# A change to a kernel

A Trainium2 kernel in raw Bass. Each change is traced through the code before it is run; then its result is given, and at the end why.

## The inputs

The reference program's inputs, by name, type and shape:

~~~text
x: float32 [8, 128, 128]
ctx_1024: float32 [8, 128, 128]
fside_BxSxS2_0: float32 [8, 128, 128]
mask_1x1xSxS2_ic1: int32 [1, 1, 128, 128]
mask_1x1xSxS2_ik0: int32 [1, 1, 128, 128]
L0_attn_gamma: float32 [128]
L0_attn_beta: float32 [128]
L0_attn_w_qkv: float32 [384, 128]
L0_xattn_Wk: float32 [128, 128]
L0_xattn_bk: float32 [128]
L0_xattn_Wv: float32 [128, 128]
L0_xattn_bv: float32 [128]
L0_xattn_Wo: float32 [128, 128]
L0_xattn_bo: float32 [128]
L0_xattn_gammas: float32 [16, 1, 1]
L0_ffn_w1: float32 [512, 128]
L0_ffn_b1: float32 [512]
L0_ffn_w2: float32 [128, 512]
L0_ffn_b2: float32 [128]
L1_attn_Wq: float32 [128, 1024]
L1_attn_Wk: float32 [128, 1024]
L1_attn_Wv: float32 [128, 1024]
L1_attn_W_pre_th: float32 [16, 16]
L1_attn_W_post_th: float32 [16, 16]
L1_attn_mem_k: float32 [16, 4, 64]
L1_attn_mem_v: float32 [16, 4, 64]
L1_attn_head_scale_params: float32 [1, 16, 1, 1]
L1_attn_Wg: float32 [128, 1024]
L1_attn_bg: float32 [1024]
L1_attn_Wo: float32 [1024, 128]
L1_xattn_Wq: float32 [128, 128]
L1_xattn_bq: float32 [128]
L1_xattn_Wk: float32 [128, 128]
L1_xattn_bk: float32 [128]
L1_xattn_Wv: float32 [128, 128]
L1_xattn_bv: float32 [128]
L1_xattn_Wo: float32 [128, 128]
L1_xattn_bo: float32 [128]
L1_ffn_attn_mask: bool [512, 512]
L1_ffn_Wg: float32 [128, 16]
L1_ffn_Wq: float32 [16, 128, 64]
L1_ffn_bq: float32 [16, 64]
L1_ffn_Wkv: float32 [16, 128, 128]
L1_ffn_bkv: float32 [16, 128]
L1_ffn_Wo: float32 [16, 64, 128]
L1_ffn_bo: float32 [128]
L1_ffn_ln_g: float32 [128]
L1_ffn_ln_b: float32 [128]
L2_attn_in_w: float32 [128, 512]
L2_attn_in_b: float32 [512]
L2_attn_conv_w: float32 [4, 1, 256]
L2_attn_conv_b: float32 [256]
L2_attn_A: float32 [256, 16]
L2_attn_Dp: float32 [256]
L2_attn_B_w: float32 [256, 16]
L2_attn_B_b: float32 [16]
L2_attn_C_w: float32 [256, 16]
L2_attn_C_b: float32 [16]
L2_attn_dt_w: float32 [256, 256]
L2_attn_dt_b: float32 [256]
L2_attn_out_w: float32 [256, 128]
L2_attn_out_b: float32 [128]
L2_xattn_w_q: float32 [128, 128]
L2_xattn_b_q: float32 [128]
L2_xattn_w_k: float32 [128, 128]
L2_xattn_b_k: float32 [128]
L2_xattn_w_v: float32 [128, 128]
L2_xattn_b_v: float32 [128]
L2_xattn_w_o: float32 [128, 128]
L2_xattn_b_o: float32 [128]
L2_ffn_w_gate: float32 [384, 128]
L2_ffn_w_up: float32 [384, 128]
L2_ffn_w_down: float32 [128, 384]
L3_attn_Wq: float32 [128, 128]
L3_attn_bq: float32 [128]
L3_attn_Wk: float32 [128, 128]
L3_attn_bk: float32 [128]
L3_attn_Wv: float32 [128, 128]
L3_attn_bv: float32 [128]
L3_attn_Wo: float32 [128, 128]
L3_attn_bo: float32 [128]
L3_xattn_Wq: float32 [128, 128]
L3_xattn_bq: float32 [128]
L3_xattn_Wk: float32 [128, 128]
L3_xattn_bk: float32 [128]
L3_xattn_Wv: float32 [128, 128]
L3_xattn_bv: float32 [128]
L3_xattn_Wo: float32 [128, 128]
L3_xattn_bo: float32 [128]
L3_xattn_prefix_k: float32 [16, 10, 8]
L3_xattn_prefix_v: float32 [16, 10, 8]
L3_ffn_Ws1: float32 [128, 64]
L3_ffn_Ws2: float32 [64, 128]
L3_ffn_W1: float32 [8, 128, 64]
L3_ffn_W2: float32 [8, 64, 128]
L3_ffn_Wr: float32 [128, 8]
~~~

## The kernel

This version passes the check below. Parts that the changes do not touch are left out, as marked.

~~~python
from contextlib import ExitStack
import numpy as np
import concourse.bass as bass
from concourse import mybir
F32, BF16, F16, F8, I32 = (mybir.dt.float32, mybir.dt.bfloat16, mybir.dt.float16,
                           mybir.dt.float8e4, mybir.dt.int32)
ALU = mybir.AluOpType
ACT = mybir.ActivationFunctionType
AX = mybir.AxisListType
LAYERS = 12
CLEAR_BEFORE = (2, 5, 8)
B, S, D = 8, 128, 128
H, DH = 16, 8
HH = 4
HALF = 8
# ... lines 16 to 25 left out
def after(eng, sem, count):
    if not isinstance(count, int) or count > 0:
        eng.wait_ge(sem, count)
class Scope:
# ... lines 30 to 36 left out
    def sb(self, name, shape, dt=F32):
        return self.stack.enter_context(self.nc.sbuf_tensor(f"{self.name}_{name}", shape, dt))
    def ps(self, name, shape, dt=F32):
        return self.stack.enter_context(self.nc.psum_tensor(f"{self.name}_{name}", shape, dt))
    def sem(self, name):
        sem = self.nc.alloc_semaphore(f"{self.name}_{name}")
        Scope.sems.append(sem)
        return sem
def clear_semaphores(nc):
    nc.clear_and_free_semaphores(Scope.sems)
    Scope.sems.clear()
    nc.all_engine_barrier()
def inverse_root(pool, cm, var, out, eps_set, out_set, count):
    n = out.shape[1]
    pool.tensor_tensor(out, var, cm.eps[:, 0:n], ALU.add).then_inc(eps_set, 1)
# ... lines 52 to 55 left out
def bcast_mid(ap, n):
    return ap.unsqueeze(1).broadcast_to([ap.shape[0], n, ap.shape[1]])
def bcast_last(ap, n):
    return ap.unsqueeze(2).broadcast_to([ap.shape[0], ap.shape[1], n])
COLS = {
    "const": [("ident", 128), ("head4", 4), ("head16", 16), ("pre_head", 8), ("cos", 128), ("sin", 128),
              ("causal", 128), ("apart", 128), ("not_first", 1), ("minus_half", 8), ("eps", 8),
              ("sel32", 32)],
    "l0a": [("l0a_wq", 128), ("l0a_wk", 128), ("l0a_wv", 128), ("l0a_gamma", 1), ("l0a_beta", 1)],
    "l0x": [("l0x_wq", 128), ("l0x_wk", 128), ("l0x_wv", 128), ("l0x_wo", 128), ("l0x_bq", 1), ("l0x_bk", 1),
            ("l0x_bv", 1), ("l0x_bo", 128), ("gammas", 16)],
    "l1x": [(f"l1x_{n}", 128) for n in ("wq", "wk", "wv", "wo")] + [("l1x_bq", 1), ("l1x_bk", 1), ("l1x_bv", 1), ("l1x_bo", 128)],
    "l2x": [(f"l2x_{n}", 128) for n in ("wq", "wk", "wv", "wo")] + [("l2x_bq", 1), ("l2x_bk", 1), ("l2x_bv", 1), ("l2x_bo", 128)],
# ... lines 69 to 75 stand in the diff
            ("l2a_bc_w", 64), ("l2a_bc_b", 1), ("l2a_A", 32), ("l2a_Dp", 2), ("l2a_out_w", 256)],
# ... lines 77 to 84 stand in the diff
    for seg, items in COLS.items():
        first = n
        for name, k in items:
            at[name] = (n, k)
            n += k
        spans[seg] = (first, n)
    rows, m = {}, 0
    for name, k in ROWS:
        rows[name] = (m, k)
        m += k
    return at, spans, n, rows, m
class LayerNorm:
    def __init__(self, sc):
# ... lines 98 to 101 left out
        self.xn = sc.sb("ln_xn", [128, D])
# ... lines 103 to 109 left out
        self.xT_set = sc.sem("ln_xT_set")
        self.x_stored = sc.sem("ln_x_stored")
    def dve_stats(self, dve, nc, cm, y, b):
        after(dve, self.xn_set, b)
        nc.vector.tensor_tensor(self.r[:], y, cm.x[:, b, :], ALU.add).then_inc(self.y_read, 1)
        dve.wait_ge(self.y_read, b + 1)
        nc.vector.bn_stats(self.stats[:], self.r[:]).then_inc(self.step, 1)
        cm.stand_alone(dve)
        dve.wait_ge(self.step, b + 1)
        nc.vector.bn_aggr(self.mv[:], self.stats[:]).then_inc(self.var_set, 1)
    def dve_scale(self, dve, nc, cm, b):
        dve.wait_ge(self.rstd_set, b + 1)
        after(dve, self.xT_mm, b)
        after(dve, self.x_stored, b)
        nc.vector.tensor_scalar(self.xn[:], self.r[:], self.mv[:, 0:1], self.rstd[:], ALU.subtract,
                                ALU.mult).then_inc(self.xn_set, 1)
    def pe_transpose(self, nc, pe, cm, out, b):
        pe.wait_ge(self.xn_set, b + 1)
        after(pe, self.xT_set, b)
        nc.tensor.transpose(out, self.xn[:], cm.ident).then_inc(self.xT_mm, 1)
    def act_copy(self, act, nc, cm, out, b):
        act.wait_ge(self.xT_mm, b + 1)
        nc.scalar.activation(cm.xT[:, b, :], out, ACT.Copy).then_inc(self.xT_set, 1)
    def pool_store(self, pool, cm, b):
        pool.wait_ge(self.var_set, b + 1)
        inverse_root(pool, cm, self.mv[:, 1:2], self.rstd[:], self.eps_set, self.rstd_set, b + 1)
        pool.wait_ge(self.xn_set, b + 1)
        pool.tensor_copy(cm.x[:, b, :], self.xn[:]).then_inc(self.x_stored, 1)
def residual_norm(nc, cm, name, y, nT_ps):
    PART = B // 2
    with Scope(nc, name) as sc:
        r = sc.sb("r", [128, B, D])
        stats, mv, rstd = sc.sb("stats", [128, B, 6]), sc.sb("mv", [128, B, 2]), sc.sb("rstd", [128, B])
        r_set, stats_set, mv_set, eps_set, rstd_set, xn_set, xT_mm, xT_set = (
            sc.sem(n) for n in ("r_set", "stats_set", "mv_set", "eps_set", "rstd_set", "xn_set", "xT_mm", "xT_set"))
        halves = [slice(0, PART), slice(PART, B)]
        with nc.Block() as block:
            @block.vector
            def _(dve):
                for n, half in enumerate(halves):
                    nc.vector.tensor_tensor(r[:, half, :], y[:, half, :], cm.x[:, half, :], ALU.add).then_inc(r_set, 1)
# ... lines 151 to 156 left out
                for n, half in enumerate(halves):
                    dve.wait_ge(rstd_set, n + 1)
                    for b in range(half.start, half.stop):
                        nc.vector.tensor_scalar(cm.x[:, b, :], r[:, b, :], mv[:, b, 0:1], rstd[:, b:b + 1],
                                                ALU.subtract, ALU.mult).then_inc(xn_set, 1)
            @block.gpsimd
            def _(pool):
                for n, half in enumerate(halves):
                    pool.wait_ge(mv_set, PART * (n + 1))
                    inverse_root(pool, cm, mv[:, half, 1], rstd[:, half], eps_set, rstd_set, n + 1)
            @block.tensor
            def _(pe):
                for b in range(B):
                    pe.wait_ge(xn_set, b + 1)
                    nc.tensor.transpose(nT_ps[:, b, :], cm.x[:, b, :], cm.ident).then_inc(xT_mm, 1)
            @block.scalar
            def _(act):
# ... lines 174 to 180 stand in the diff
    scale = DH ** -0.5
    w = lambda n: cm.col(f"{name}_{n}")
    r = lambda n: cm.row(f"{name}_{n}")
    with Scope(nc, name) as sc:
        bankA, bankB, bankC, bankD = (sc.ps(f"bank{c}", [128, 512]) for c in "ABCD")
        scores = sc.ps("scores", [128, 2, HALF, S])
        qk_ps = bankA[:].rearrange("p (n t) -> p n t", n=4)
        v_ps, y_ps = bankC[:, 0:D], bankC[:, D:2 * D]
        oT_ps, nT_ps = bankD[:, 0:D], bankD[:, D:2 * D]
        sums_ps = bankB[:].rearrange("p (g t) -> p g t", g=HH)
        sums_q = bankB[:].rearrange("p (h e) -> p h e", e=32)
        q = sc.sb("q", [128, S])
        km = sc.sb("km", [128, HH, S])
        vsrc = sc.sb("vsrc", [128, S])
        v = sc.sb("v", [128, H, 32])
        mx = sc.sb("mx", [128, 2, HALF])
        W = S + 1 if distance else S
        prob_wide = sc.sb("prob", [128, 2, HALF, W])
        prob = prob_wide[:, :, :, 0:S]
        probT = sc.sb("probT", [128, 2, HALF, S])
        rz = sc.sb("rz", [128, H])
        sums = sc.sb("sums", [128, HH, S])
        o = sc.sb("o", [128, D])
        oT = sc.sb("oT", [128, D])
        ln = LayerNorm(sc)
        if rope:
            turned = sc.sb("turned", [128, 2, S])
        if prefix:
            pre_ps = bankA[:, 0:HALF * PRE].rearrange("p (h m) -> p h m", m=PRE)
            preT_ps = bankD[0:HALF * PRE, 2 * D:2 * D + S]
            kpre = sc.sb("kpre", [128, H, PRE])
            vpre = sc.sb("vpre", [HALF * PRE, 2, HALF, 32])
            mpre = sc.sb("mpre", [128, 2, HALF])
            ppre = sc.sb("ppre", [128, 2, HALF, PRE])
            ppreT = sc.sb("ppreT", [128, 2, S])
# ... lines 216 to 222 left out
        consts_set, zero_set = sc.sem("consts_set"), sc.sem("zero_set")
        vsrc_set = sc.sem("vsrc_set")
        qk_mm = sc.sem("qk_mm")
        qk_set = sc.sem("qk_set")
        v_mm, v_set = sc.sem("v_mm"), sc.sem("v_set")
        scores_mm = sc.sem("scores_mm")
        max_set, diff_set, prob_set = sc.sem("max_set"), sc.sem("diff_set"), sc.sem("prob_set")
        probT_mm, probT_set = sc.sem("probT_mm"), sc.sem("probT_set")
        o_mm, recip_set, o_set = sc.sem("o_mm"), sc.sem("recip_set"), sc.sem("o_set")
        sums_set, sums_mm = sc.sem("sums_set"), sc.sem("sums_mm")
        oT_mm, oT_set, y_mm = sc.sem("oT_mm"), sc.sem("oT_set"), sc.sem("y_mm")
        skip_set = sc.sem("skip_set")
        turn_set = sc.sem("turn_set")
        preT_mm, preT_set = sc.sem("preT_mm"), sc.sem("preT_set")
        dist_dve, dist_act = sc.sem("dist_dve"), sc.sem("dist_act")
        (first_set, left_set, product_set, zsum_set, inverse_set, root_set, zroot_set, coef_set, exponent_set,
         effect_set, scaled_set, max2_set, second_set) = (sc.sem(n) if distance else None for n in (
             "first_set", "left_set", "product_set", "zsum_set", "inverse_set", "root_set", "zroot_set", "coef_set",
             "exponent_set", "effect_set", "scaled_set", "max2_set", "second_set"))
        ahead_mm, aheadT_mm, aheadT_set = (sc.sem(n) if distance else None for n in
                                           ("ahead_mm", "aheadT_mm", "aheadT_set"))
        bias_mask = cm.masks[mask] if mask else None
        with nc.Block() as block:
            @block.gpsimd
            def _(pool):
                if kv == "ctx":
                    pool.wait_ge(cm.ctx_loaded, 16)
                pool.memset(v[:], 0.0).then_inc(zero_set, 1)
                pool.wait_ge(zero_set, 1)
                pool.memset(v[:, :, DH:DH + 1], 1.0).then_inc(consts_set, 1)
                pool.tensor_copy(vsrc[:], kvT[:, 0, :]).then_inc(vsrc_set, 1)
                if project:
                    cm.need(pool, name)
                    pool.tensor_tensor(cm.x[:], cm.x[:], bcast_mid(w("bo"), B), ALU.add).then_inc(skip_set, 1)
                with pool.Fori(1, B) as b:
                    pool.wait_ge(v_mm, b)
                    pool.tensor_copy(vsrc[:], kvT[:, b, :]).then_inc(vsrc_set, 1)
# ... lines 260 to 262 left out
            def _(pe):
                cm.need(pe, name)
                if kv == "ctx":
                    pe.wait_ge(cm.ctx_loaded, 16)
                def project_qk(b):
# ... lines 268 to 270 left out
                    last = nc.tensor.matmul(qk_ps[:, 0, :], w("wq"), xT[:, b, :], start=True, stop=True)
                    last = nc.tensor.matmul(qk_ps[:, 1, :], w("wk"), kvT[:, b, :], start=True, stop=True)
                    if rope:
                        nc.tensor.matmul(qk_ps[:, 2, :], w("wq2"), xT[:, b, :], start=True, stop=True)
                        last = nc.tensor.matmul(qk_ps[:, 3, :], w("wk2"), kvT[:, b, :], start=True, stop=True)
                    last.then_inc(qk_mm, 1)
                def project_v(b):
# ... lines 278 to 280 left out
                    mm = nc.tensor.matmul(v_ps, vsrc[:], w("wv"), start=True, stop=not prefix)
                    if prefix:
                        mm = nc.tensor.matmul(v_ps, cm.ones_row, r("bv"), start=False, stop=True)
                    mm.then_inc(v_mm, 1)
                def score(b, half):
                    pe.wait_ge(qk_set, b + 1)
# ... lines 287 to 289 left out
                    bank = lambda g: scores[:, half, HH * (g % 2):HH * (g % 2) + HH, :]
# ... lines 291 to 296 left out
                    for g in pair:
                        rows = slice(32 * g, 32 * g + 32)
# ... lines 299 to 308 left out
                def transpose_probs(b, half):
                    pe.wait_ge(prob_set, 2 * b + half + 1)
                    for h in range(HALF):
                        mm = nc.tensor.transpose(scores[:, half, h, :], prob[:, half, h, :], cm.ident)
                        if distance and h == HH - 1:
                            mm.then_inc(aheadT_mm, 1)
                    mm.then_inc(probT_mm, 1)
# ... lines 316 to 323 left out
                def weigh(b, half):
# ... lines 325 to 343 left out
                def transpose_sums(b):
                    pe.wait_ge(sums_set, b + 1)
                    for g in range(HH):
                        mm = nc.tensor.transpose(bankB[:, g * 128:(g + 1) * 128], sums[:, g, :], cm.ident)
                    mm.then_inc(sums_mm, 1)
                def transpose_out(b, more_prefix):
                    pe.wait_ge(o_set, b + 1)
                    after(pe, ln.xT_set, b)
                    if prefix:
                        pe.wait_ge(preT_set, 2 * b + 2 + more_prefix)
                    nc.tensor.transpose(oT_ps, o[:], cm.ident).then_inc(oT_mm, 1)
                def project_out(b, more_v):
                    pe.wait_ge(oT_set, b + 1)
                    pe.wait_ge(v_set, b + 1 + more_v)
                    after(pe, ln.y_read, b)
                    nc.tensor.matmul(y_ps, oT[:], w("wo"), start=True, stop=True).then_inc(y_mm, 1)
# ... lines 360 to 409 left out
                def copy_v(b):
                    act.wait_ge(v_mm, b + 1)
                    after(act, o_mm, 2 * b)
                    nc.scalar.activation(v[:, :, 0:DH], v_ps.rearrange("p (h e) -> p h e", e=DH),
                                         ACT.Copy).then_inc(v_set, 1)
# ... lines 415 to 430 left out
                def exponential(b, half):
                    act.wait_ge(second_set if distance else diff_set, 2 * b + half + 1)
                    if prefix:
                        nc.scalar.activation(ppre[:, half, :, :], ppre[:, half, :, :], ACT.Exp, scale=scale)
                    nc.scalar.activation(prob[:, half, :, :], prob[:, half, :, :], ACT.Exp,
                                         scale=scale).then_inc(prob_set, 1)
                def copy_sums(b):
                    act.wait_ge(o_mm, 2 * b + 2)
                    after(act, sums_mm, b)
                    nc.scalar.activation(sums[:], sums_ps, ACT.Copy).then_inc(sums_set, 1)
# ... lines 441 to 504 left out
                    nc.vector.tensor_tensor(kpre[:], bcast_mid(w("pk"), H), bcast_last(cm.col("head16"), PRE),
                                            ALU.mult).then_inc(consts_set, 1)
# ... lines 507 to 553 left out
                        nc.vector.tensor_tensor(km[:], bcast_mid(k_flat[:], HH), bcast_last(cm.col("head4"), S),
                                                ALU.mult).then_inc(qk_set, 1)
                        return
                    if bias:
                        nc.vector.tensor_scalar(q[:], qk_ps[:, 0, :], w("bq"), None, ALU.add)
# ... lines 559 to 669 left out
                    sc_k = sc.sb("k_flat", [128, S])
# ... lines 671 to 679 left out
        y_ps, nT_ps, b2_ps = sc.ps("y_ps", [128, B, D]), sc.ps("nT_ps", [128, B, S]), sc.ps("b2_ps", [128, 512])
# ... lines 681 to 686 left out
        h_mm, h_set, y_mm, y_set = sc.sem("h_mm"), sc.sem("h_set"), sc.sem("y_mm"), sc.sem("y_set")
# ... lines 688 to 691 left out
                nc.vector.tensor_copy(b2h[:], cm.row("l0f_b2")).then_inc(set_up, 1)
# ... lines 693 to 727 left out
EXPERTS, EF = 8, 64
# ... lines 729 to 735 left out
        y_ps, nT_ps = sc.ps("y_ps", [128, B, D]), sc.ps("nT_ps", [128, B, S])
# ... lines 737 to 746 left out
        rows = lambda c: slice(0, 128 if c < CH3 else EF)
# ... lines 748 to 852 left out
        y_ps, nT_ps = (proj_ps[:, n:n + 2, :].rearrange("p n (b d) -> p (n b) d", d=D) for n in (0, 2))
# ... lines 854 to 961 left out
DI, CH, ST = 256, 2, 16
# ... lines 963 to 981 left out
        zeroed, mm = sc.sem("zeroed"), sc.sem("mm")
# ... lines 983 to 994 left out
            def _(pool):
                pool.memset(xz[:], 0.0).then_inc(zeroed, 1)
                pool.memset(decay[:], 0.0).then_inc(zeroed, 1)
# ... lines 998 to 1071 left out
                    nc.tensor.matmul(y_ps, cm.ones_row, cm.row("l2a_out_b"), start=False,
                                     stop=True)
# ... lines 1074 to 1208 left out
        gb_ps, nT_ps = sc.ps("gb_ps", [128, 512]), sc.ps("nT_ps", [128, B, S])
# ... lines 1210 to 1216 left out
            def _(pool):
                cm.need(pool, "const")
                pool.wait_ge(mv_set, B)
                inverse_root(pool, cm, mv[:, :, 1], rstd[:], eps_set, rstd_set, 1)
            @block.tensor
            def _(pe):
                nc.tensor.matmul(gb_ps[:, 0:2 * D], cm.ones_row, cm.row("l1f_ln"), start=True,
                                 stop=True).then_inc(gb_mm, 1)
# ... lines 1225 to 1245 left out
J = S + MEM
TOPK = 64
QK_SCALE = 10.0
TCH = H * E1 // 128
ROWS_K = 16
# ... lines 1251 to 1258 left out
        rows = sc.sb("rows", [128, S, J])
# ... lines 1260 to 1266 left out
        v_ps = t_ps
        kT_ps = d_ps[:].rearrange("p a n -> p (a n)")
        wq, wk, wv = (sc.sb(n, [128, H * E1]) for n in ("wq", "wk", "wv"))
# ... lines 1270 to 1286 left out
            def _(sp):
                for t, name, sem in ((wq, "l1a_wq", wq_in), (wk, "l1a_wk", wk_in), (wv, "l1a_wv", wv_in)):
                    sp.dma_start(t[:], cm.A[name]).then_inc(sem, 16)
                with sp.Fori(0, B) as b:
                    sp.wait_ge(dots_act, 3 * b + 3)
                    sp.wait_ge(dots_dve, 3 * b + 3)
                    sp.dma_start(scores_dram[b].rearrange("g i j -> i g j"), dots[:]).then_inc(stored, 16)
                sp.wait_ge(stored, 16 * B)
            @block.gpsimd
            def _(pool):
                cm.need(pool, "const")
                pool.wait_ge(mem_dve, 2)
                pool.tensor_tensor(mem_norm[:], mem_norm[:], cm.minus_half[0:32, 0:2], ALU.pow).then_inc(mem_inv, 1)
# ... lines 1300 to 1440 left out
        pre, post = sc.sb("pre", [128, 128]), sc.sb("post", [128, 128])
        score, weight = sc.sb("score", [128, 2, ROWS_K * J]), sc.sb("weight", [128, 2, ROWS_K * J])
# ... lines 1443 to 1460 left out
            def _(sp):
                for k in ORDER_K:
                    r = slice(ROWS_K * k, ROWS_K * (k + 1))
                    sp.dma_start(rows[:, r, :], scores_dram.rearrange("b g i j -> (b g) i j")[:, r, :]) \
                        .then_inc(loaded_rows[k], 16)
                sp.wait_ge(mem_set, BLOCKS_K)
                sp.dma_start(mem_dram, mem_w[:]).then_inc(mem_stored, 16)
                sp.wait_ge(mem_stored, 16)
# ... lines 1469 to 1632 left out
def mixed_output(nc, cm, mem_dram, rows, v_all):
    with Scope(nc, "l1o") as sc:
        o_ps = [sc.ps(f"o_ps{n}", [128, 1024]) for n in range(2)]
        g_ps = sc.ps("g_ps", [128, 1024])
        y_ps, nT_ps = sc.ps("y_ps", [128, 512]), sc.ps("nT_ps", [128, 512])
        ln = LayerNorm(sc)
        wg, wo = sc.sb("wg", [128, H * E1]), sc.sb("wo", [128, TCH, D])
# ... lines 1640 to 1643 left out
        (w_in, mem_in, wo_set, g_mm, g_add, g_set, o_mm, og_set, y_mm) = (sc.sem(n) for n in names)
        flat = lambda z: z[:].rearrange("p c t -> p (c t)")
        chunk = lambda z, c: z[:, c * 128:(c + 1) * 128]
        with nc.Block() as block:
            @block.sync
            def _(sp):
                for t, name in ((wg, "l1a_wg"), (wo, "l1a_wo"), (mem_v, "l1a_mv")):
                    sp.dma_start(t[:], cm.A[name]).then_inc(w_in, 16)
                sp.dma_start(mem_w[:], mem_dram.rearrange("(b h) m i -> (h m) b i", b=B)).then_inc(mem_in, 16)
            @block.gpsimd
            def _(pool):
                with pool.Fori(0, B) as b:
                    ln.pool_store(pool, cm, b)
            @block.tensor
            def _(pe):
# ... lines 1659 to 1677 left out
                for b in range(B + 1):
                    if b < B:
# ... lines 1680 to 1685 left out
                        for h in range(H):
                            at = E1 * (h % 2)
                            mm = nc.tensor.matmul(chunk(o_ps[b % 2], h // 2)[at:at + E1, :],
                                                  v_all[:, b, h * E1:(h + 1) * E1], rows[:, :, b * H + h],
                                                  start=False, stop=True, skip_group_check=True,
                                                  tile_position=(0, at))
# ... lines 1692 to 1700 left out
            def _(act):
                for b in range(B):
                    act.wait_ge(g_add, b + 1)
                    nc.scalar.activation(flat(gate), flat(gate), ACT.Sigmoid).then_inc(g_set, 1)
                    if b >= 2:
                        ln.act_copy(act, nc, cm, nT_ps[:, 0:D], b - 2)
                for p in (B - 2, B - 1):
                    ln.act_copy(act, nc, cm, nT_ps[:, 0:D], p)
            @block.vector
            def _(dve):
                dve.wait_ge(w_in, 48)
                nc.vector.tensor_tensor(wo[:], wo[:], bcast_last(cm.col("l1a_hs"), D), ALU.mult).then_inc(wo_set, 1)
                def bias(b):
# ... lines 1714 to 1719 left out
                for b in range(B + 1):
                    if b < B:
                        dve.wait_ge(g_set, b + 1)
                        dve.wait_ge(o_mm, b + 1)
                        if b:
                            dve.wait_ge(y_mm, b)
# ... lines 1726 to 1728 left out
                    if b:
                        dve.wait_ge(y_mm, b)
                        ln.dve_stats(dve, nc, cm, y_ps[:, 0:D], b - 1)
                        ln.dve_scale(dve, nc, cm, b - 1)
def load_and_norm(nc, cm, load, set_masks):
    with Scope(nc, "ln_in") as sc:
# ... lines 1735 to 1739 left out
        with nc.Block() as block:
            @block.sync
            def _(sp):
                load(sp)
            @block.vector
            def _(dve):
# ... lines 1746 to 1752 left out
                for b in range(B):
                    nc.vector.tensor_scalar(xh[:, b, :], cm.x[:, b, :], mv[:, b, 0:1], rstd[:, b:b + 1],
                                            ALU.subtract, ALU.mult).then_inc(xh_set, 1)
                set_masks(dve)
            @block.gpsimd
            def _(pool):
                cm.need(pool, "const")
                pool.wait_ge(mv_set, B)
                inverse_root(pool, cm, mv[:, :, 1], rstd[:], eps_set, rstd_set, 1)
            @block.tensor
            def _(pe):
                cm.need(pe, "const")
                for b in range(B):
                    pe.wait_ge(xh_set, b + 1)
                    nc.tensor.transpose(xhT[:, b // 2, b % 2 * S:(b % 2 + 1) * S], xh[:, b, :],
                                        cm.ident).then_inc(xhT_mm, 1)
            @block.scalar
            def _(act):
                cm.need(act, "l0a")
                for b in range(0, B, 2):
                    act.wait_ge(xhT_mm, b + 2)
                    nc.scalar.activation(cm.xnT[:, b:b + 2, :], xhT[:, b // 2, 0:2 * S], ACT.Identity,
                                         scale=cm.col("l0a_gamma"), bias=cm.col("l0a_beta")).then_inc(xnT_set, 1)
def program(nc, A, out):
    at, spans, n_cols, rows, n_rows = offsets()
    with ExitStack() as ctx:
        sb = lambda name, shape, dt=F32: ctx.enter_context(nc.sbuf_tensor(name, shape, dt))
        sem = lambda name: ctx.enter_context(nc.semaphore(name))
        cm = Common()
        cm.A = A
        pack, row_pack = sb("pack", [128, n_cols]), sb("row_pack", [1, n_rows])
        cm.x, cm.xT, ctxT = (sb(n, [128, B, S]) for n in ("x_tok", "xT", "ctxT"))
# ... lines 1785 to 1787 left out
        ident_bf = sb("ident_bf", [128, 128], BF16)
        cm.ctxT, cm.pdiff, cm.ident_bf = ctxT, pdiff[:], ident_bf
        cm.col = lambda name: pack[:, at[name][0]:at[name][0] + at[name][1]]
        cm.row = lambda name: row_pack[:, rows[name][0]:rows[name][0] + rows[name][1]]
        cm.ident, cm.minus_half, cm.eps = cm.col("ident"), cm.col("minus_half"), cm.col("eps")
        cm.gammas = cm.col("gammas")
        cm.ones_row = cm.row("ones")
        cm.masks = {"causal": mask_f[:, 0, :], "ic1": mask_f[:, 1, :], "ik0": mask_f[:, 2, :]}
        cm.x_loaded, out_stored, masks_set = sem("x_loaded"), sem("out_stored"), sem("masks_set")
        masks_loaded, rows_loaded = sem("masks_loaded"), sem("rows_loaded")
        ctx_loaded, pdiff_loaded = sem("ctx_loaded"), sem("pdiff_loaded")
        cm.ctx_loaded, cm.pdiff_loaded = ctx_loaded, pdiff_loaded
        loaded = {seg: sem(f"loaded_{seg}") for seg in spans}
        def need(eng, seg):
            eng.wait_ge(loaded[seg], 16)
        def stand_alone(eng):
            eng.wait_ge(cm.x_loaded, 16)
        cm.need, cm.stand_alone = need, stand_alone
        def load(sp):
# ... lines 1807 to 1812 left out
            sp.dma_start(mask_i[:], A["masks"].rearrange("n i j -> i n j")).then_inc(masks_loaded, 16)
            sp.dma_start(row_pack[:], A["row_pack"]).then_inc(rows_loaded, 16)
            sp.dma_start(ctxT[:], A["ctxT"].rearrange("b d t -> d b t")).then_inc(ctx_loaded, 16)
# ... lines 1816 to 1820 left out
        def set_masks(dve):
            cm.need(dve, "const")
            dve.wait_ge(masks_loaded, 16)
            nc.vector.tensor_copy(ident_bf[:], cm.ident).then_inc(masks_set, 1)
            nc.vector.tensor_scalar(mask_f[:, 0, :], cm.col("causal"), NEG, None, ALU.mult).then_inc(masks_set, 1)
            nc.vector.tensor_scalar(mask_f[:, 1:3, :], mask_i[:], 0, NEG, ALU.is_equal,
                                    ALU.mult).then_inc(masks_set, 1)
            dve.wait_ge(rows_loaded, 16)
        Scope.sems.clear()
        with Scope(nc, "l0") as sc:
            cm.xnT = sc.sb("xnT", [128, B, S])
            load_and_norm(nc, cm, load, set_masks)
            attention(nc, cm, "l0a", mask="causal", project=False, src="xn")
        for layer in range(1, LAYERS):
# ... lines 1835 to 1841 stand in the diff
                mixed_attention(nc, cm)
            if layer == 4:
                attention(nc, cm, "l1x", kv="ctx", bias=True, mask="ik0")
            if layer == 5:
                chosen_tokens_ffn(nc, cm)
            if layer == 6:
                state_space(nc, cm)
            if layer == 7:
                attention(nc, cm, "l2x", kv="ctx", bias=True)
# ... lines 1851 to 1860 left out
            def _(sp):
                sp.dma_start(out.rearrange("b t d -> t b d"), cm.x[:]).then_inc(out_stored, 16)
                sp.wait_ge(out_stored, 16)
def layout(I):
    f = np.float32
    p = np.arange(128)
    at, spans, n_cols, rows, n_rows = offsets()
    freq = 1.0 / 10000.0 ** (np.arange(0, DH, 2, dtype=f) / DH)
    angle = freq.astype(f)[(p % DH) // 2][:, None] * np.arange(S, dtype=f)[None, :]
    c = {
# ... lines 1871 to 1880 left out
        "minus_half": np.full((128, 8), -0.5, f),
        "sel32": (p[:, None] % 32 == np.arange(32)).astype(f),
    }
    w = np.asarray(I["L0_attn_w_qkv"])
    c |= {"l0a_wq": w[0:128].T, "l0a_wk": w[128:256].T, "l0a_wv": w[256:384].T,
          "l0a_gamma": I["L0_attn_gamma"][:, None], "l0a_beta": I["L0_attn_beta"][:, None]}
    r = {"ones": np.ones((1, 128), f)}
    def plain(name, full, wq, wk, wv, wo, bq, bk, bv, bo, turn):
        t = (lambda a: a.T) if turn else (lambda a: a)
        for key, n in (("wq", wq), ("wk", wk), ("wv", wv), ("wo", wo)):
# ... lines 1891 to 1900 stand in the diff
    plain("l1x", "L1_xattn", "Wq", "Wk", "Wv", "Wo", "bq", "bk", "bv", "bo", True)
    plain("l2x", "L2_xattn", "w_q", "w_k", "w_v", "w_o", "b_q", "b_k", "b_v", "b_o", True)
    plain("l3a", "L3_attn", "Wq", "Wk", "Wv", "Wo", "bq", "bk", "bv", "bo", False)
    for n in ("q", "k"):
        c[f"l3a_w{n}2"] = c[f"l3a_w{n}"][:, p ^ 1]
        c[f"l3a_b{n}2"] = c[f"l3a_b{n}"][p ^ 1]
    plain("l3x", "L3_xattn", "Wq", "Wk", "Wv", "Wo", "bq", "bk", "bv", "bo", False)
    c["l3x_pk"] = np.asarray(I["L3_xattn_prefix_k"]).transpose(0, 2, 1).reshape(128, PRE)
    pv = np.asarray(I["L3_xattn_prefix_v"]).reshape(2, HALF * PRE, DH)
    for half in range(2):
# ... lines 1911 to 1916 stand in the diff
        pack[0:c[name].shape[0], a:a + k] = c[name].reshape(c[name].shape[0], k)
    row_pack = np.zeros((1, n_rows), f)
    for name, (a, k) in rows.items():
        row_pack[:, a:a + k] = r[name]
    mem_v = np.zeros((H, MEM, H, E1), f)
    for h in range(H):
        mem_v[h, :, h, :] = np.asarray(I["L1_attn_mem_v"])[h]
    return {"l1a_wq": np.asarray(I["L1_attn_Wq"]), "l1a_wk": np.asarray(I["L1_attn_Wk"]),
            "l1a_wv": np.asarray(I["L1_attn_Wv"]), "l1a_wg": np.asarray(I["L1_attn_Wg"]),
# ... lines 1926 to 1973 left out
~~~

## The check

Each version is built for the chip and then run in the instruction-level simulator with its race detector on. The run must end, and the outputs must be finite and agree with the reference within bounds. A version can fail by a data race, a semaphore race, a deadlock, NaN or inf, wrong values, a read of memory that it has not written, or a refusal by the build. The simulator fills memory that was never written with NaN and refuses most reads of bytes that still belong to an earlier tile. The race detector takes semaphore waits and drains, with what follows from them, as order. Queue order serves between TensorE's matmuls and transposes, except in the row-tile case below; on another engine it does not order a compute instruction's write after an earlier compute instruction's read, whatever the distance. It also counts as data races, when nothing orders them, two engines on one PSUM bank and 32-partition quadrant, reads included; two matmuls from different row tiles of one tiling mode into one bank and quadrant; and two Pool instructions in which different Q7 cores both read or both write the same 16 partitions, the cores being counted from each operand's start partition. A wait on an engine's compute instruction covers its earlier compute instructions. Most reads of SBUF or PSUM bytes last written under another tensor's name are refused, padding included.

## Change 1, to the kernel above

~~~diff
--- before.py
+++ after.py
@@ -69,7 +69,8 @@
     "l3a": [(f"l3a_{n}", 128) for n in ("wq", "wk", "wv", "wo", "wq2", "wk2")]
            + [(f"l3a_{n}", 1) for n in ("bq", "bk", "bq2", "bk2", "bv")] + [("l3a_bo", 128)],
     "l3x": [(f"l3x_{n}", 128) for n in ("wq", "wk", "wv", "wo")]
-           + [("l3x_bq", 1), ("l3x_bk", 1), ("l3x_bo", 128), ("l3x_pk", 10), ("l3x_pv0", 32), ("l3x_pv1", 32)],
+           + [("l3x_bq", 1), ("l3x_bk", 1), ("l3x_bo", 128), ("l3x_pk", 10), ("l3x_pv0", 32), ("l3x_pv1", 32),
+              ("l3x_bv", 1), ("l3x_bv0", 32), ("l3x_bv1", 32)],
     "l0f": [("l0f_w1", 512), ("l0f_w2", 512), ("l0f_b1", 4)],
     "l1a": [("l1a_pre", 128), ("l1a_post", 128), ("same_batch", 128), ("l1a_hs", 8), ("l1a_bg", 8), ("l1a_mk", 128)],
     "l2a": [("l2a_in_w", 512), ("l2a_in_b", 4), ("l2a_conv", 10), ("l2a_dt_w", 512), ("l2a_dt_b", 2),
@@ -77,8 +78,7 @@
     "l2f": [("l2f_w", 1152)],
     "l3f": [("l3f_w1", 512), ("l3f_ws1r", 72), ("l3f_w2", 512), ("l3f_ws2", 128)],
 }
-ROWS = [("l0f_b2", 128), ("l2a_out_b", 128), ("l1f_ln", 256), ("ones", 128),
-        ("l3x_bv", 128)]
+ROWS = [("l0f_b2", 128), ("l2a_out_b", 128), ("l1f_ln", 256), ("ones", 128)]
 PRE = 10
 def offsets():
     at, spans, n = {}, {}, 0
@@ -174,7 +174,345 @@
                 for n, half in enumerate(halves):
                     act.wait_ge(xT_mm, PART * (n + 1))
                     nc.scalar.activation(cm.xT[:, half, :], nT_ps[:, half, :], ACT.Copy).then_inc(xT_set, 1)
-def attention(nc, cm, name, kv="x", bias=False, mask=None, project=True, rope=False,
+def attention(nc, cm, name, kv="x", bias=False, mask=None, project=True, rope=False, prefix=False, src="x"):
+    xT = cm.xnT if src == "xn" else cm.xT
+    kvT = cm.ctxT if kv == "ctx" else xT
+    scale = DH ** -0.5
+    steps = 5 if prefix else 4
+    w = lambda n: cm.col(f"{name}_{n}")
+    with Scope(nc, name) as sc:
+        qk_bank, sums_bank, row_bank, turn_bank = (sc.ps(n, [128, 512]) for n in ("qk_ps", "sums_ps", "row_ps", "turn_ps"))
+        scores = sc.ps("scores", [128, 2, HALF, S])
+        qk_ps = qk_bank[:].rearrange("p (n t) -> p n t", n=4)
+        sums_ps = sums_bank[:].rearrange("p (g t) -> p g t", g=HH)
+        sums_q = sums_bank[:].rearrange("p (h e) -> p h e", e=32)
+        v_ps, y_ps, oT_ps, nT_ps = (row_bank[:, n * D:(n + 1) * D] for n in range(4))
+        turn_ps = turn_bank[:].rearrange("p (h t) -> p h t", h=HH)
+        q = [sc.sb(f"q{n}", [128, S]) for n in range(2)]
+        km = [sc.sb(f"km{n}", [128, HH, S]) for n in range(2)]
+        v = [sc.sb(f"v{n}", [128, H, 32]) for n in range(2)]
+        prob = [sc.sb(f"prob{n}", [128, 2, HALF, S]) for n in range(2)]
+        probT = [sc.sb(f"probT{n}", [128, 2, HALF, S]) for n in range(2)]
+        mx = sc.sb("mx", [128, 2, HALF])
+        rz = sc.sb("rz", [128, H])
+        sums = sc.sb("sums", [128, HH, S])
+        o = sc.sb("o", [128, D])
+        oT = sc.sb("oT", [128, D])
+        ln = LayerNorm(sc)
+        if rope:
+            turned = sc.sb("turned", [128, 2, S])
+            k_flat = sc.sb("k_flat", [128, S])
+        if prefix:
+            pre_ps = qk_bank[:, 2 * S:2 * S + H * PRE].rearrange("p (h m) -> p h m", m=PRE)
+            kpre = sc.sb("kpre", [128, H, PRE])
+            vown = sc.sb("vown", [HALF * PRE, 2, 32])
+            vpre = sc.sb("vpre", [HALF * PRE, 2, HALF, 32])
+            pre = sc.sb("pre", [128, H, PRE])
+            mpre = sc.sb("mpre", [128, H])
+            ppre = [sc.sb(f"ppre{n}", [128, 2, HALF, PRE]) for n in range(2)]
+            ppreT = [sc.sb(f"ppreT{n}", [HALF * PRE, 2, S]) for n in range(2)]
+        (zero_set, consts_set, skip_set, qk_mm, qk_set, turn_set, v_mm, v_set, scores_mm, max_set, diff_set, prob_set,
+         turn_mm, turn_copied, weigh_mm, sums_set, sums_mm, recip_set, o_set, oT_mm, oT_set, y_mm) = (
+            sc.sem(n) for n in ("zero_set", "consts_set", "skip_set", "qk_mm", "qk_set", "turn_set", "v_mm", "v_set",
+                                "scores_mm", "max_set", "diff_set", "prob_set", "turn_mm", "turn_copied", "weigh_mm",
+                                "sums_set", "sums_mm", "recip_set", "o_set", "oT_mm", "oT_set", "y_mm"))
+        if prefix:
+            vown_set, pre_mm, pre_copied, pre_max, pre_diff, pre_set = (
+                sc.sem(n) for n in ("vown_set", "pre_mm", "pre_copied", "pre_max", "pre_diff", "pre_set"))
+        bias_mask = cm.masks[mask] if mask else None
+        inside = lambda b: 0 <= b < B
+        def turn(b, half, part):
+            if half and prefix:
+                return steps * b + 3 + part
+            return steps * b + 2 * half + part
+        pre_turn = lambda b: steps * b + 2
+        with nc.Block() as block:
+            @block.gpsimd
+            def _(pool):
+                for n in range(2):
+                    pool.memset(v[n][:], 0.0).then_inc(zero_set, 1)
+                for n in range(2):
+                    pool.wait_ge(zero_set, n + 1)
+                    pool.memset(v[n][:, :, DH:DH + 1], 1.0).then_inc(consts_set, 1)
+                if project:
+                    cm.need(pool, name)
+                    pool.tensor_tensor(cm.x[:], cm.x[:], bcast_mid(w("bo"), B), ALU.add).then_inc(skip_set, 1)
+                for b in range(B):
+                    ln.pool_store(pool, cm, b)
+            @block.tensor
+            def _(pe):
+                cm.need(pe, name)
+                if kv == "ctx":
+                    pe.wait_ge(cm.ctx_loaded, 16)
+                def project_qk(b):
+                    after(pe, qk_set, b)
+                    if prefix:
+                        after(pe, pre_copied, b - 1)
+                    nc.tensor.matmul(qk_ps[:, 0, :], w("wq"), xT[:, b, :], start=True, stop=True)
+                    mm = nc.tensor.matmul(qk_ps[:, 1, :], w("wk"), kvT[:, b, :], start=True, stop=True)
+                    if rope:
+                        nc.tensor.matmul(qk_ps[:, 2, :], w("wq2"), xT[:, b, :], start=True, stop=True)
+                        mm = nc.tensor.matmul(qk_ps[:, 3, :], w("wk2"), kvT[:, b, :], start=True, stop=True)
+                    mm.then_inc(qk_mm, 1)
+                def score(b):
+                    pe.wait_ge(qk_set, b + 1)
+                    after(pe, diff_set, 2 * b)
+                    bank = lambda g: scores[:, g // 2, HH * (g % 2):HH * (g % 2) + HH, :]
+                    if bias_mask is not None:
+                        for g in range(HH):
+                            nc.tensor.matmul(bank(g), cm.ident_bf[:], bcast_mid(bias_mask, HH), start=True, stop=False)
+                    for g in range(HH):
+                        rows = slice(32 * g, 32 * g + 32)
+                        mm = nc.tensor.matmul(bank(g), q[b % 2][rows, :], km[b % 2][rows, :, :],
+                                              start=bias_mask is None, stop=True)
+                        if g % 2:
+                            mm.then_inc(scores_mm, 1)
+                def score_prefix(b):
+                    if prefix:
+                        pe.wait_ge(consts_set, 5)
+                        pe.wait_ge(qk_set, min(b + 2, B))
+                        nc.tensor.matmul(pre_ps, q[b % 2][:], kpre[:], start=True, stop=True).then_inc(pre_mm, 1)
+                def transpose_probs(b, half, part):
+                    pe.wait_ge(prob_set, 2 * b + half + 1)
+                    after(pe, turn_copied, turn(b, half, part))
+                    for n in range(HH):
+                        mm = nc.tensor.transpose(turn_ps[:, n, :], prob[b % 2][:, half, HH * part + n, :], cm.ident)
+                    mm.then_inc(turn_mm, 1)
+                def transpose_prefix(b):
+                    if prefix:
+                        pe.wait_ge(pre_set, b + 1)
+                        pe.wait_ge(turn_copied, pre_turn(b))
+                        for half in range(2):
+                            mm = nc.tensor.transpose(turn_ps[0:HALF * PRE, half, :],
+                                                     ppre[b % 2][:, half, :, :].rearrange("p h m -> p (h m)"), cm.ident)
+                        mm.then_inc(turn_mm, 1)
+                def project_v(b):
+                    after(pe, ln.xT_set, b - 2)
+                    nc.tensor.matmul(v_ps, kvT[:, b, :], w("wv"), start=True, stop=True).then_inc(v_mm, 1)
+                def weigh(b, half):
+                    if half == 0:
+                        pe.wait_ge(v_set, b + 1)
+                        after(pe, o_set, b)
+                    pe.wait_ge(turn_copied, turn(b, half, 1) + 1)
+                    if prefix:
+                        pe.wait_ge(turn_copied, pre_turn(b) + 1)
+                        for g in range(2):
+                            nc.tensor.matmul(sums_ps[:, 2 * half + g, :],
+                                             vpre[:, half, HH * g:HH * g + HH, :].rearrange("p h e -> p (h e)"),
+                                             ppreT[b % 2][:, half, :], start=half == 0 and g == 0, stop=False,
+                                             skip_group_check=True)
+                    for h in range(HALF):
+                        at = 32 * (h % HH)
+                        mm = nc.tensor.matmul(sums_ps[at:at + 32, 2 * half + h // HH, :], v[b % 2][:, HALF * half + h, :],
+                                              probT[b % 2][:, half, h, :], start=not prefix, stop=True,
+                                              skip_group_check=prefix, tile_position=(0, at))
+                    mm.then_inc(weigh_mm, 1)
+                def transpose_sums(b):
+                    pe.wait_ge(sums_set, b + 1)
+                    for g in range(HH):
+                        mm = nc.tensor.transpose(sums_bank[:, g * 128:(g + 1) * 128], sums[:, g, :], cm.ident)
+                    mm.then_inc(sums_mm, 1)
+                def transpose_out(b):
+                    if project:
+                        pe.wait_ge(o_set, b + 1)
+                        pe.wait_ge(v_set, min(b + 3, B))
+                        after(pe, ln.xT_set, b)
+                        nc.tensor.transpose(oT_ps, o[:], cm.ident).then_inc(oT_mm, 1)
+                def project_out(b):
+                    if project:
+                        pe.wait_ge(oT_set, b + 1)
+                        nc.tensor.matmul(y_ps, oT[:], w("wo"), start=True, stop=True).then_inc(y_mm, 1)
+                def transpose_norm(b):
+                    pe.wait_ge(v_set, min(b + 3, B))
+                    ln.pe_transpose(nc, pe, cm, nT_ps, b)
+                pe.wait_ge(consts_set, 2)
+                project_qk(0)
+                for now in range(-1, B + 2):
+                    if inside(now + 1):
+                        score(now + 1)
+                        if now < 0:
+                            project_qk(1)
+                        score_prefix(now + 1)
+                    if inside(now):
+                        transpose_probs(now, 0, 1)
+                    if inside(now - 1):
+                        transpose_sums(now - 1)
+                    if inside(now - 2):
+                        transpose_norm(now - 2)
+                    if inside(now):
+                        transpose_prefix(now)
+                        transpose_probs(now, 1, 0)
+                    if inside(now + 1):
+                        project_v(now + 1)
+                    if inside(now + 3):
+                        project_qk(now + 3)
+                    if inside(now):
+                        transpose_probs(now, 1, 1)
+                    if inside(now - 1):
+                        transpose_out(now - 1)
+                    if inside(now):
+                        weigh(now, 0)
+                    if inside(now + 1):
+                        transpose_probs(now + 1, 0, 0)
+                    if inside(now - 1):
+                        project_out(now - 1)
+                    if inside(now):
+                        weigh(now, 1)
+            @block.scalar
+            def _(act):
+                cm.need(act, name)
+                def copy_probT(b, half, part):
+                    act.wait_ge(turn_mm, turn(b, half, part) + 1)
+                    after(act, weigh_mm, 2 * (b - 2) + half + 1)
+                    nc.scalar.activation(probT[b % 2][:, half, HH * part:HH * part + HH, :], turn_ps,
+                                         ACT.Copy).then_inc(turn_copied, 1)
+                def copy_prefix(b):
+                    if prefix:
+                        act.wait_ge(turn_mm, pre_turn(b) + 1)
+                        after(act, weigh_mm, 2 * (b - 1))
+                        nc.scalar.activation(ppreT[b % 2][:], turn_ps[0:HALF * PRE, 0:2, :],
+                                             ACT.Copy).then_inc(turn_copied, 1)
+                def exponential(b, half):
+                    act.wait_ge(diff_set, 2 * b + half + 1)
+                    nc.scalar.activation(prob[b % 2][:, half, :, :], prob[b % 2][:, half, :, :], ACT.Exp,
+                                         scale=scale).then_inc(prob_set, 1)
+                def exponential_prefix(b):
+                    if prefix:
+                        act.wait_ge(pre_diff, b + 1)
+                        nc.scalar.activation(ppre[b % 2][:], ppre[b % 2][:], ACT.Exp, scale=scale).then_inc(pre_set, 1)
+                def copy_v(b):
+                    act.wait_ge(v_mm, b + 1)
+                    act.wait_ge(consts_set, 2)
+                    after(act, weigh_mm, 2 * (b - 1))
+                    nc.scalar.activation(v[b % 2][:, :, 0:DH], v_ps.rearrange("p (h e) -> p h e", e=DH),
+                                         ACT.Copy).then_inc(v_set, 1)
+                def copy_sums(b):
+                    act.wait_ge(weigh_mm, 2 * b + 2)
+                    after(act, sums_mm, b)
+                    nc.scalar.activation(sums[:], sums_ps, ACT.Copy).then_inc(sums_set, 1)
+                def copy_out(b):
+                    if project:
+                        act.wait_ge(oT_mm, b + 1)
+                        nc.scalar.activation(oT[:], oT_ps, ACT.Identity, bias=w("bv")).then_inc(oT_set, 1)
+                for now in range(-1, B + 2):
+                    if inside(now):
+                        copy_probT(now, 0, 0)
+                        exponential(now, 1)
+                        exponential_prefix(now)
+                        copy_probT(now, 0, 1)
+                    if inside(now - 2):
+                        ln.act_copy(act, nc, cm, nT_ps, now - 2)
+                    if inside(now):
+                        copy_prefix(now)
+                        copy_probT(now, 1, 0)
+                    if inside(now + 1):
+                        copy_v(now + 1)
+                        exponential(now + 1, 0)
+                    if inside(now):
+                        copy_probT(now, 1, 1)
+                    if inside(now - 1):
+                        copy_out(now - 1)
+                    if inside(now):
+                        copy_sums(now)
+            @block.vector
+            def _(dve):
+                cm.need(dve, name)
+                if prefix:
+                    nc.vector.tensor_tensor(kpre[:], bcast_mid(w("pk"), H), bcast_last(cm.col("head16"), PRE),
+                                            ALU.mult).then_inc(consts_set, 1)
+                    for half in range(2):
+                        nc.vector.tensor_tensor(vown[:, half, :], w(f"pv{half}")[0:HALF * PRE, :],
+                                                w(f"bv{half}")[0:HALF * PRE, :], ALU.subtract).then_inc(vown_set, 1)
+                    for half in range(2):
+                        dve.wait_ge(vown_set, half + 1)
+                        nc.vector.tensor_tensor(vpre[:, half, :, :], bcast_mid(vown[:, half, :], HALF),
+                                                bcast_last(cm.col("pre_head")[0:HALF * PRE, :], 32),
+                                                ALU.mult).then_inc(consts_set, 1)
+                def copy_qk(b):
+                    dve.wait_ge(qk_mm, b + 1)
+                    after(dve, scores_mm, 2 * (b - 1))
+                    if prefix:
+                        after(dve, pre_mm, b - 1)
+                    if rope:
+                        for n, bn in ((0, "bq"), (1, "bk")):
+                            nc.vector.scalar_tensor_tensor(
+                                out=turned[:, 0, :], in0=qk_ps[:, n, :], scalar=w(bn), in1=cm.col("cos"),
+                                op0=ALU.add, op1=ALU.mult).then_inc(turn_set, 1)
+                            nc.vector.scalar_tensor_tensor(
+                                out=turned[:, 1, :], in0=qk_ps[:, 2 + n, :], scalar=w(bn + "2"),
+                                in1=cm.col("sin"), op0=ALU.add, op1=ALU.mult).then_inc(turn_set, 1)
+                            dve.wait_ge(turn_set, 6 * b + 3 * n + 2)
+                            nc.vector.tensor_tensor((k_flat if n else q[b % 2])[:], turned[:, 0, :], turned[:, 1, :],
+                                                    ALU.add).then_inc(turn_set, 1)
+                            dve.wait_ge(turn_set, 6 * b + 3 * n + 3)
+                        nc.vector.tensor_tensor(km[b % 2][:], bcast_mid(k_flat[:], HH),
+                                                bcast_last(cm.col("head4"), S), ALU.mult).then_inc(qk_set, 1)
+                    elif bias:
+                        nc.vector.tensor_scalar(q[b % 2][:], qk_ps[:, 0, :], w("bq"), None, ALU.add)
+                        nc.vector.scalar_tensor_tensor(
+                            out=km[b % 2][:], in0=bcast_mid(qk_ps[:, 1, :], HH), scalar=w("bk"),
+                            in1=bcast_last(cm.col("head4"), S), op0=ALU.add, op1=ALU.mult).then_inc(qk_set, 1)
+                    else:
+                        nc.vector.tensor_copy(q[b % 2][:], qk_ps[:, 0, :])
+                        nc.vector.tensor_tensor(km[b % 2][:], bcast_mid(qk_ps[:, 1, :], HH),
+                                                bcast_last(cm.col("head4"), S), ALU.mult).then_inc(qk_set, 1)
+                def prefix_maximum(b):
+                    if prefix:
+                        dve.wait_ge(pre_mm, b + 1)
+                        after(dve, pre_diff, b)
+                        nc.vector.tensor_copy(pre[:], pre_ps).then_inc(pre_copied, 1)
+                        dve.wait_ge(pre_copied, b + 1)
+                        nc.vector.tensor_reduce(mpre[:], pre[:], AX.X, ALU.max).then_inc(pre_max, 1)
+                def maximum(b, half):
+                    s, m = scores[:, half, :, :], mx[:, half, :]
+                    per = 2 if prefix else 1
+                    dve.wait_ge(scores_mm, 2 * b + half + 1)
+                    nc.vector.tensor_reduce(m, s, AX.X, ALU.max).then_inc(max_set, 1)
+                    dve.wait_ge(max_set, per * (2 * b + half) + 1)
+                    if prefix:
+                        dve.wait_ge(pre_max, b + 1)
+                        nc.vector.tensor_tensor(m, m, mpre[:, HALF * half:HALF * half + HALF], ALU.max) \
+                            .then_inc(max_set, 1)
+                        dve.wait_ge(max_set, per * (2 * b + half) + 2)
+                    after(dve, turn_mm, turn(b - 2, half, 1) + 1)
+                    nc.vector.tensor_tensor(prob[b % 2][:, half, :, :], s, bcast_last(m, S),
+                                            ALU.subtract).then_inc(diff_set, 1)
+                def prefix_difference(b):
+                    if prefix:
+                        after(dve, turn_mm, pre_turn(b - 2) + 1)
+                        nc.vector.tensor_tensor(ppre[b % 2][:].rearrange("p a h m -> p (a h) m"), pre[:],
+                                                bcast_last(mx[:].rearrange("p a h -> p (a h)"), PRE),
+                                                ALU.subtract).then_inc(pre_diff, 1)
+                def divide(b):
+                    dve.wait_ge(sums_mm, b + 1)
+                    nc.vector.reciprocal(rz[:], sums_q[:, :, DH]).then_inc(recip_set, 1)
+                    dve.wait_ge(recip_set, b + 1)
+                    if project:
+                        after(dve, oT_mm, b)
+                    nc.vector.tensor_tensor(o[:].rearrange("p (h e) -> p h e", e=DH), sums_q[:, :, 0:DH],
+                                            bcast_last(rz[:], DH), ALU.mult).then_inc(o_set, 1)
+                def statistics(b):
+                    dve.wait_ge(y_mm if project else o_set, b + 1)
+                    if project and b == 0:
+                        dve.wait_ge(skip_set, 1)
+                    ln.dve_stats(dve, nc, cm, y_ps if project else o[:], b)
+                copy_qk(0)
+                for now in range(-1, B + 2):
+                    if inside(now - 2):
+                        statistics(now - 2)
+                    if inside(now + 2):
+                        copy_qk(now + 2)
+                    if inside(now - 2):
+                        ln.dve_scale(dve, nc, cm, now - 2)
+                    if inside(now + 1):
+                        prefix_maximum(now + 1)
+                        maximum(now + 1, 0)
+                    if inside(now - 1):
+                        divide(now - 1)
+                    if inside(now + 1):
+                        maximum(now + 1, 1)
+                        prefix_difference(now + 1)
+def distance_attention(nc, cm, name, kv="x", bias=False, mask=None, project=True, rope=False,
               prefix=False, distance=False, src="x"):
     xT = cm.xnT if src == "xn" else cm.xT
     kvT = cm.ctxT if kv == "ctx" else xT
@@ -1835,7 +2173,7 @@
             if layer in CLEAR_BEFORE:
                 clear_semaphores(nc)
             if layer == 1:
-                attention(nc, cm, "l0x", kv="ctx", bias=True, mask="ic1", distance=True)
+                distance_attention(nc, cm, "l0x", kv="ctx", bias=True, mask="ic1", distance=True)
             if layer == 2:
                 quantized_ffn(nc, cm)
             if layer == 3:
@@ -1891,10 +2229,7 @@
             c[f"{name}_{key}"] = t(np.asarray(I[f"{full}_{n}"]))
         for key, n in (("bq", bq), ("bk", bk)):
             c[f"{name}_{key}"] = np.asarray(I[f"{full}_{n}"])[:, None]
-        if name == "l3x":
-            r[f"{name}_bv"] = np.asarray(I[f"{full}_{bv}"])[None, :]
-        else:
-            c[f"{name}_bv"] = np.asarray(I[f"{full}_{bv}"])[:, None]
+        c[f"{name}_bv"] = np.asarray(I[f"{full}_{bv}"])[:, None]
         c[f"{name}_bo"] = np.broadcast_to(np.asarray(I[f"{full}_{bo}"])[None, :], (128, D))
     plain("l0x", "L0_xattn", "Wk", "Wk", "Wv", "Wo", "bk", "bk", "bv", "bo", True)
     c["gammas"] = np.broadcast_to(np.asarray(I["L0_xattn_gammas"]).reshape(1, H), (128, H))
@@ -1911,6 +2246,9 @@
         a = np.zeros((128, 32), f)
         a[0:HALF * PRE, 0:DH], a[0:HALF * PRE, DH] = pv[half], 1
         c[f"l3x_pv{half}"] = a
+        a = np.zeros((128, 32), f)
+        a[0:HALF * PRE, 0:DH] = np.repeat(np.asarray(I["L3_xattn_bv"]).reshape(2, HALF, DH)[half], PRE, axis=0)
+        c[f"l3x_bv{half}"] = a
     layout_more(I, c, r)
     pack = np.zeros((128, n_cols), f)
     for name, (a, k) in at.items():
~~~

### Trace

1. Hunks in order.
- `COLS["l3x"]` gains `l3x_bv`, `l3x_bv0` and `l3x_bv1`: 65 columns of `pack`.
- `ROWS` loses `l3x_bv`.
- A new `attention` has PSUM `qk_ps`, `sums_ps`, `row_ps`, `turn_ps` and `scores`. `q`, `km`, `v`, `prob` and `probT` are doubled, and all semaphores and loops are rewritten. The old function becomes `distance_attention`, used for `l0x`.
- `plain` always puts `bv` into `c`; two `l3x_bv{half}` arrays are built.

2. Space and banks. The four named PSUM tensors take one bank each. `scores` is 2*8*128*4 = 8192 bytes, four banks, so eight in all. In SBUF, `prob` and `probT` take 16 KiB each per partition, and `km` and `v` 4 KiB each. The growth is about 20 KiB, less than `rows` `[128, S, J]` alone takes elsewhere. In `pre_ps`, columns 256 to 416 fit the bank.

3. Prefix arithmetic. `vown` is `pv - bv`, and column 8 stays 1 - 0. `copy_out` adds `bias=w("bv")` after normalisation. The result is own values plus prefix values less bv, plus bv once, which is right. `np.repeat(..., PRE, axis=0)` gives row h*10+m, the order in which `ppre` is flattened.

4. Turn bank. Prefix indices for batch b are 5b, 5b+1, 5b+2 (prefix), 5b+3 and 5b+4. PE issues (b,0,0) at step b-1 and the rest at step b, and ACT copies in the same order. Each transpose waits for `turn_copied` equal to its own index, so the previous copy is done. For b=1, half 1, the reuse guard on `prob` is 5*(-1)+3+1+1 = 0, which is skipped because slot 1 is fresh. For b=2 it is 5: batch 0 has been transposed.

5. Row bank: can `project_v(1)` write while `copy_v(0)` reads? `after(pe, ln.xT_set, -1)` gives nothing. But `transpose_probs(0,1,0)` stands before it and waits for `prob_set` 2, an ACT instruction after `copy_v(0)`; this is ordered. At now=3, `transpose_out(2)` waits for `v_set` 5, so `copy_v(4)` is done, and `xT_set` 2. `project_out` waits for `oT_set`. `y_ps` is read before `xn_set`, and the later nT transpose waits for `xn_set`. At now=7, `min(b+3, B)` caps the count at 8. The Trainium skill makes two engines on one bank and quadrant a collision; here none are left unordered.

6. Sums bank. `weigh(b,0)` waits for `o_set` b, so `divide(b-1)` has read. `transpose_sums` waits for `sums_set`, `divide` for `sums_mm`. With prefix, only the half 0, g 0 matmul has `start`; it writes 128 partitions, so by the Trainium skill it clears the bits of the whole bank in all four quadrants. Other columns overwrite first and then accumulate. Without prefix, each head starts alone and nothing accumulates between heads.

7. QK bank. `score_prefix(b)` waits for `qk_set` b+2, and `project_qk(b)` for `qk_set` b and `pre_copied` b-1. At step -1: `project_qk(1)`, then `score_prefix(0)` after both copies, then `project_qk(2)` after `pre_copied` 1. DVE reads are finished before each write.

8. DVE writes after DVE reads. `mx`: `prefix_maximum(b)` waits for `pre_diff` b, which covers the last reader. `k_flat`: the next copy waits for `qk_mm` b+2, and that matmul waited for `qk_set` b+1. `turned`: turn counts 6b+3n+3 guard it. `rz`: `sums_mm` follows `weigh`, which waited for `o_set`. `r`, `xn` and `o` are guarded by `xn_set`, `x_stored` and `xT_mm`, and by `y_read` or `oT_mm`. All close.

9. Deadlock. In a middle step, now=3, DVE needs `y_mm` 2 (PE step 2), `qk_mm` 6 (PE step 2), then `scores_mm` 9 (PE step 3, from `qk_set` 5). PE's `transpose_norm(1)` needs `dve_scale(1)`, which comes before `maximum(4,0)`. `divide(2)` needs `transpose_sums(2)`, before which only `transpose_probs(3,0,1)` stands, needing ACT's earlier copy. At now=8 and 9 only the tail is left. No cycle is found.

10. Set-up semaphores. Pool: `pool.memset(v[n][:, :, DH:DH + 1], 1.0).then_inc(consts_set, 1)`, two increments. With prefix, DVE adds three to the same semaphore: one for `kpre`, and two for `vpre` by `ALU.mult).then_inc(consts_set, 1)`. The waits are `pe.wait_ge(consts_set, 2)` before `project_qk(0)`, `act.wait_ge(consts_set, 2)` in `copy_v`, and `pe.wait_ge(consts_set, 5)` in `score_prefix`.
Does anything order Pool's two before DVE's three? DVE waits only for its segment and `vown_set`; Pool waits only for `zero_set`. Neither waits for the other, and no DVE wait before the third increment depends on PE. So count 2 may be two Pool increments, one of each, or `kpre` and one `vpre`.
Without prefix, 2 is the full total and the wait is exact.

11. Does another order rescue it? The ACT wait comes after `v_mm`; `project_v(0)` follows PE's wait for 5, so all five increments are already in, and the data in `v` is safe. The wait for 5 is the full total. The first PE wait for 2 has nothing before it except the segment load, so different increments can meet it. Its following matmuls do not touch `v`, so no data race follows, but the check counts the wait itself.

12. Is the prefix path run? The `l3x` call is in omitted lines. The prefix columns are still packed, including new ones used only by `attention` with `prefix`, so that layer must use it. Layers `l0a`, `l1x`, `l2x` and `l3a` do not have the fault.

13. Forecast: data, banks and values close. The remaining fault is the intermediate wait for 2 on a semaphore raised unordered by Pool and DVE in `l3x`; it holds on every schedule as an ambiguity. A semaphore race is expected. Some doubt stays, since the omitted call and the detector's exact criterion decide it.

Verdict before the run: it fails with a semaphore race (chance of passing: 24 in 100).

### Result

The version failed with a semaphore race.

~~~text
SemaphoreRace: PE (I-11052) waits for semaphore $175 l3x_consts_set >= 2, which can be met by DVE (I-11994) (incremented it to 1), DVE (I-11998) (incremented it to 2) and also by DVE (I-11994) (incremented it to 1), DVE (I-11998) (incremented it to 2), DVE (I-12000) (incremented it to 4): on hardware the wait may pass after either.
~~~

## Trying a fix

Step 10 found this: PE's wait for $175 l3x_consts_set >= 2 can be met by the DVE increments I-11994 and I-11998, likely `kpre` and the first `vpre`. I-12000, likely the second `vpre`, reaches 4. DVE's three increments need a semaphore of their own.

~~~diff
--- before.py
+++ after.py
@@ -218,6 +218,6 @@
                                 "sums_set", "sums_mm", "recip_set", "o_set", "oT_mm", "oT_set", "y_mm"))
         if prefix:
-            vown_set, pre_mm, pre_copied, pre_max, pre_diff, pre_set = (
-                sc.sem(n) for n in ("vown_set", "pre_mm", "pre_copied", "pre_max", "pre_diff", "pre_set"))
+            vown_set, pre_consts, pre_mm, pre_copied, pre_max, pre_diff, pre_set = (
+                sc.sem(n) for n in ("vown_set", "pre_consts", "pre_mm", "pre_copied", "pre_max", "pre_diff", "pre_set"))
         bias_mask = cm.masks[mask] if mask else None
         inside = lambda b: 0 <= b < B
@@ -270,5 +270,5 @@
                 def score_prefix(b):
                     if prefix:
-                        pe.wait_ge(consts_set, 5)
+                        pe.wait_ge(pre_consts, 3)
                         pe.wait_ge(qk_set, min(b + 2, B))
                         nc.tensor.matmul(pre_ps, q[b % 2][:], kpre[:], start=True, stop=True).then_inc(pre_mm, 1)
@@ -420,5 +420,5 @@
                 if prefix:
                     nc.vector.tensor_tensor(kpre[:], bcast_mid(w("pk"), H), bcast_last(cm.col("head16"), PRE),
-                                            ALU.mult).then_inc(consts_set, 1)
+                                            ALU.mult).then_inc(pre_consts, 1)
                     for half in range(2):
                         nc.vector.tensor_tensor(vown[:, half, :], w(f"pv{half}")[0:HALF * PRE, :],
@@ -428,5 +428,5 @@
                         nc.vector.tensor_tensor(vpre[:, half, :, :], bcast_mid(vown[:, half, :], HALF),
                                                 bcast_last(cm.col("pre_head")[0:HALF * PRE, :], 32),
-                                                ALU.mult).then_inc(consts_set, 1)
+                                                ALU.mult).then_inc(pre_consts, 1)
                 def copy_qk(b):
                     dve.wait_ge(qk_mm, b + 1)
~~~

`consts_set` then gets only Pool's two increments, so both waits for 2 count its full total. `pre_consts` gets DVE's three, and `score_prefix` waits for all of them before `kpre` and `vpre` are read. Only the prefix layer allocates one more semaphore, a small risk. A further fault in `l3x` that the first one hid is the larger risk, though its bank and buffer guards close when recounted. Chance of passing: 84 in 100.

The patched version passed the check.

The run confirms that the named wait was the fault and that none showed behind it in the simulator; the patched version was not run on a chip. The patch cures it and gives up nothing of the change: `score_prefix(0)` still waits for both `vpre` writes, as before. `distance_attention` prints the same DVE increment of `consts_set` for `kpre`; its `l0x` call sets no `prefix`, and its waits are left out, so the run does not test that increment.

## Why change 1 failed

An increment that a wait did not count is safe when it is ordered after the wait, or after the increments that were counted. In the message the wait is met by DVE's first two increments, and Pool's two are ordered after neither; where Pool's two meet it, the same holds of DVE's three. The rule comes from the check and its message. By the code a chip would not be harmed: the matmuls between the early wait and the wait for 5 never touch `v`, and every later access to `v` by PE or ACT comes after that wait for the full total. What protected `consts_set` in the passing kernel stands in left-out lines.

The trace in hindsight. Step 10 decided it. Step 11 rightly found the data safe. Its "nothing before it except the segment load" passes over `pe.wait_ge(cm.ctx_loaded, 16)`, which also stands before the wait for 2 when `kv == "ctx"`; that wait orders none of the increments.

Step 9 is false in "before which only `transpose_probs(3,0,1)` stands": in that PE step `score(4)` and, with prefix, `score_prefix(4)` also come before `transpose_sums(2)`. They need `qk_set` 5 and 6 and `diff_set` 8, which DVE raises before `divide(2)`, so no cycle arises.

Step 12 inferred the prefix call from packed columns; DVE's increments of `l3x_consts_set` in the message settle it, since in the new `attention` DVE raises that semaphore only under `if prefix:`. The doubt in step 13 over the detector's criterion is settled too. The pass of the patched version bears out, in the simulator, the closings on banks, values and deadlock.

To carry over. When a change lets two unordered engines raise one semaphore by 1 each time, sum all increments on each configuration and compare each wait with that total: a wait for less, as PE's 2 of 5 here, can be met by the wrong engine's increments, unless an earlier wait of the waiter already shows enough increments in, as before ACT's wait for 2, or those it does not count are ordered after the wait or after those it does. Give each producer's data its own semaphore where a consumer needs only part.
